# Sliding-window attention between two softmax-gated low-rank expert layers, with normalisation

A Trainium2 kernel in raw Bass for eight cores, and a series of changes to it. Each change is traced through the code, then its result is given.

Each core normalises 17 row tiles and runs a gated expert layer on them (`W1`, ReLU, logits, softmax, `V`, scaling, `U`). It then runs windowed attention over eight pairs of heads, the `Wo` product, and the expert layer again on 16 tiles. Python code builds one instruction list per engine, and each call but an inner `mm` returns a token (semaphore, count) that later calls pass to `p.wait`. SBUF tiles sit at fixed byte offsets that the phases reuse, and `Pool` objects hand out small buffers together with the tokens that free them. Most products rotate over PSUM banks whose `ended` token is awaited before reuse. DMAs on sync, scalar and gpsimd load, store and transpose tiles, and each adds 16 to a named semaphore.

## The inputs

The reference program's inputs, by name, type and shape, before any split over the cores:

~~~text
L0_attn_hidden_states: float32 [4, 4096, 2048]
L0_attn_Wq: float32 [2048, 2048]
L0_attn_Wk: float32 [2048, 2048]
L0_attn_Wv: float32 [2048, 2048]
L0_attn_Wo: float32 [2048, 2048]
L0_ffn_U: float32 [8, 2048, 64]
L0_ffn_V: float32 [8, 64, 2048]
L0_ffn_W1: float32 [2048, 2048]
L0_ffn_b1: float32 [2048]
L0_ffn_W2: float32 [2048, 8]
L0_ffn_b2: float32 [8]
~~~

## The kernel

This version passes the check below.

~~~python
from collections import deque
from contextlib import ExitStack
import numpy as np
import ml_dtypes
import concourse.bass as bass
import concourse.mybir as mybir
from concourse.bass_utils import run_bass_kernel_spmd
F32 = mybir.dt.float32
BF16 = mybir.dt.bfloat16
AF = mybir.ActivationFunctionType
ALU = mybir.AluOpType
AX = mybir.AxisListType
BF = ml_dtypes.bfloat16
D = 2048
NT = 17
NQ = 16
NEG = -1.0e30
EPS = 1e-5
QSCALE = float(128 ** -0.5)
BLOCKS = [[(0, 1), (1, 2), (3, 2)], [(5, 2), (7, 1)], [(8, 3)], [(11, 3)], [(14, 3)]]
GROUPS = [(0, 3), (3, 2), (5, 3), (8, 3), (11, 3), (14, 3)]
QGROUPS = [(0, 3), (3, 2), (5, 3), (8, 3), (11, 3), (14, 2)]
NG = 6
GROUP_OF = {t: g for g, (a, n) in enumerate(GROUPS) for t in range(a, a + n)}
PAIRS = 8
ENGS = ("sync", "scalar", "vector", "tensor", "gpsimd")
class Sem:
    __slots__ = ("h", "n")
    def __init__(self, h):
        self.h = h
        self.n = 0
class Prog:
    def __init__(self, nc, new_sem):
        self.nc = nc
        self.new_sem = new_sem
        self.queue = {e: [] for e in ENGS}
        self.waited = {e: {} for e in ENGS}
        self.done = {}
        self.before = {}
    def stage(self, name):
        for eng, short in (("vector", "dve"), ("scalar", "act"), ("tensor", "pe"),
                           ("gpsimd", "pool")):
            self.done[eng] = self.new_sem(f"{short}_{name}")
    def wait(self, eng, *tokens):
        for tok in tokens:
            if tok is None:
                continue
            sem, v = tok
            if v <= 0 or self.waited[eng].get(id(sem), 0) >= v:
                continue
            self.waited[eng][id(sem)] = v
            self.queue[eng].append(("wait", sem, v))
    def op(self, eng, fn, *tokens):
        self.wait(eng, self.before.get(eng), *tokens)
        sem = self.done[eng]
        sem.n += 1
        self.queue[eng].append(("op", fn, sem, 1))
        self.before[eng] = (sem, sem.n)
        return self.before[eng]
    def mm(self, fn, last=False):
        if not last:
            self.queue["tensor"].append(("op", fn, None, 0))
            return None
        sem = self.done["tensor"]
        sem.n += 1
        self.queue["tensor"].append(("op", fn, sem, 1))
        return (sem, sem.n)
    def dma(self, eng, sem, dst, src, *tokens):
        self.wait(eng, *tokens)
        sem.n += 16
        self.queue[eng].append(("op", lambda e: e.dma_start(dst, src), sem, 16))
        return (sem, sem.n)
    def dma_turn(self, sem, dst, src, *tokens):
        self.wait("sync", *tokens)
        sem.n += 16
        self.queue["sync"].append(("op", lambda e: e.dma_start_transpose(dst, src), sem, 16))
        return (sem, sem.n)
    def flush(self):
        with self.nc.Block() as blk:
            def body(lst):
                def run(e):
                    for kind, a, sem, v in lst:
                        if kind == "wait":
                            e.wait_ge(a.h, sem)
                        else:
                            ins = a(e)
                            if sem is not None:
                                ins.then_inc(sem.h, v)
                return run
            lists = {e: [(k, a, b, (c[0] if c else None)) for k, a, b, *c in self.queue[e]]
                     for e in ENGS}
            blk.sync(body(lists["sync"]))
            blk.scalar(body(lists["scalar"]))
            blk.vector(body(lists["vector"]))
            blk.tensor(body(lists["tensor"]))
            blk.gpsimd(body(lists["gpsimd"]))
class Pool:
    def __init__(self, buffers):
        self.free = deque((b, ()) for b in buffers)
    def take(self):
        return self.free.popleft()
    def give(self, b, *tokens):
        self.free.append((b, tokens))
class Banks:
    def __init__(self, handles):
        self.handles = handles
        self.ended = [None] * len(handles)
        self.at = 0
    def next(self):
        i = self.at
        self.at = (i + 1) % len(self.handles)
        return i, self.handles[i], self.ended[i]
def build_nc():
    nc = bass.Bass("TRN2", target_bir_lowering=False)
    dx = nc.dram_tensor("x", [NT * 128, D], F32, kind="ExternalInput")
    dw1 = nc.dram_tensor("w1", [D, D], F32, kind="ExternalInput")
    dwq = nc.dram_tensor("wq", [PAIRS * 128, 4096], F32, kind="ExternalInput")
    dwk = nc.dram_tensor("wk", [PAIRS * 128, 4096], F32, kind="ExternalInput")
    dwv = nc.dram_tensor("wv", [PAIRS * 128, 4096], F32, kind="ExternalInput")
    dwo = nc.dram_tensor("wo", [4 * 128, 8192], F32, kind="ExternalInput")
    dvf = nc.dram_tensor("vflat", [128, 8192], F32, kind="ExternalInput")
    duf = nc.dram_tensor("uflat", [128, 8192], F32, kind="ExternalInput")
    dw2 = nc.dram_tensor("w2p", [128, 128], F32, kind="ExternalInput")
    db1 = nc.dram_tensor("b1t", [128, 16], F32, kind="ExternalInput")
    db2 = nc.dram_tensor("b2b", [128, 8], F32, kind="ExternalInput")
    didb = nc.dram_tensor("d_idb", [128, 128], BF16, kind="ExternalInput")
    dy = nc.dram_tensor("y", [NQ * 128, D], F32, kind="ExternalOutput")
    x1d = nc.dram_tensor("x1d", [NQ * 128, D], F32, kind="Internal")
    x2d = nc.dram_tensor("x2d", [NQ * 128, D], F32, kind="Internal")
    xn2d = nc.dram_tensor("xn2d", [NT * 128, D], BF16, kind="Internal")
    od = nc.dram_tensor("od", [NQ * 128, D], BF16, kind="Internal")
    ctx = ExitStack()
    base = (nc.sbuf_base + 31) // 32 * 32
    def at(name, off, cols, dt):
        return nc.alloc_sbuf_tensor_at(name, [128, cols], dt, offset=base + off)
    def psum(name, cols):
        return ctx.enter_context(nc.psum_tensor(name, [128, cols], F32))
    sems = {}
    def S(name):
        if name not in sems:
            sems[name] = Sem(ctx.enter_context(nc.semaphore(name)))
        return sems[name]
    p = Prog(nc, S)
    def view(t, off, *dims):
        if isinstance(t, bass.AP):
            off += t.offset
            t = t.tensor
        return bass.AP(t, off, [[t.ap().ap[0][0], 128], *[list(d) for d in dims]])
    W1a = [at(f"W1a{e}", 4096 * e, D, BF16) for e in range(16)]
    Va = at("Va", 65536, 8192, BF16)
    Ua = at("Ua", 81920, 8192, BF16)
    Xa = [at(f"Xa{s}", 98304 + 8192 * s, D, F32) for s in range(7)]
    xnTa = at("xnTa", 155648, 6 * D, BF16)
    xna = [at(f"xna{s}", 180224 + 4096 * s, D, BF16) for s in range(5)]
    hTa = [at(f"hTa{s}", 200704 + 768 * s, 384, BF16) for s in range(3)]
    zta = [at(f"zta{s}", 203008 + 1024 * s, 512, BF16) for s in range(3)]
    zTa = [at(f"zTa{s}", 206080 + 1024 * s, 512, BF16) for s in range(4)]
    xn2T = at("xn2T", 0, NT * D, BF16)
    Praw = [at(f"Praw{s}", 73728 + 3072 * s, 768, F32) for s in range(2)]
    Pn = [at(f"Pn{s}", 79872 + 1536 * s, 768, BF16) for s in range(3)]
    PTs = [at(f"PTs{s}", 84480 + 1536 * s, 768, BF16) for s in range(4)]
    ost = [at(f"ost{s}", 90624 + 1536 * s, 768, BF16) for s in range(3)]
    slab = [122880, 98304]
    wkS = [at(f"wkS{s}", slab[s], 4096, BF16) for s in range(2)]
    wqS = [at(f"wqS{s}", slab[s] + 8192, 4096, BF16) for s in range(2)]
    wvS = [at(f"wvS{s}", slab[s] + 16384, 4096, BF16) for s in range(2)]
    kqv = [147456, 173056]
    Kb = [at(f"Kb{s}", kqv[s], 2 * NT * 128, BF16) for s in range(2)]
    Vb = [at(f"Vb{s}", kqv[s] + 8704, NT * 256, BF16) for s in range(2)]
    Qb = [at(f"Qb{s}", kqv[s] + 17408, 2 * NQ * 128, BF16) for s in range(2)]
    woff = [122880, 0, 16384, 32768]
    Wo = [at(f"Wo{s}", woff[s], 8192, BF16) for s in range(4)]
    Ob = at("Ob", 147456, 6 * D, BF16)
    xslots = [139264, 49152, 57344, 98304, 106496, 114688, 65536, 90112]
    Xc = [at(f"Xc{i}", o, D, F32) for i, o in enumerate(xslots)]
    W1c = [at(f"W1c{s}", o, 8192, BF16) for s, o in enumerate((73728, 122880, 0, 16384))]
    Vc = at("Vc", 147456, 8192, BF16)
    Uc = at("Uc", 32768, 8192, BF16)
    xnTc = at("xnTc", 173056, 6 * D, BF16)
    xnc = [at(f"xnc{s}", 197632 + 4096 * s, D, BF16) for s in range(2)]
    hTc = [at(f"hTc{s}", 205824 + 768 * s, 384, BF16) for s in range(3)]
    ztc = [at(f"ztc{s}", 163840 + 1024 * s, 512, BF16) for s in range(3)]
    zTc = [at(f"zTc{s}", 166912 + 1024 * s, 512, BF16) for s in range(4)]
    small = [210400]
    def tiny(name, cols, dt):
        size = cols * (4 if dt == F32 else 2)
        t = at(name, small[0], cols, dt)
        small[0] += (size + 31) // 32 * 32
        return t
    W2b = tiny("W2b", 128, BF16)
    b1T = tiny("b1T", 16, F32)
    B2b = tiny("B2b", 8, F32)
    idb = tiny("idb", 128, BF16)
    lnb = [tiny(f"lnb{s}", 32, F32) for s in range(4)]
    mhalf = tiny("mhalf", 1, F32)
    lgb = tiny("lgb", 40, F32)
    exb = tiny("exb", 40, F32)
    alb = [tiny(f"alb{s}", 40, F32) for s in range(2)]
    smb = tiny("smb", 15, F32)
    att = [tiny(f"att{s}", 8, F32) for s in range(2)]
    R = [psum(f"R{i}", 512) for i in range(4)]
    pX = psum("pX", 1024)
    pS = psum("pS", 1024)
    R.append(pX[:, 0:512])
    pL = pX[:, 512:1024]
    pT = pS.bitcast(BF16)
    Sb = [pS, pX]
    def rows(dram, r):
        return dram[r * 128:(r + 1) * 128, :]
    p.stage("first")
    cst = {}
    for name, dst, src in (("idb", idb, didb), ("b1t", b1T, db1), ("b2b", B2b, db2)):
        cst[name] = p.dma("scalar", S("c_" + name), dst[:, :], src[:, :])
    cst["mhalf"] = p.op("vector", lambda e: e.memset(mhalf[:, :], -0.5))
    tbank = {"at": 0, "ended": [None, None]}
    def transposes(src_cols, n, tokens):
        b = tbank["at"]
        tbank["at"] = 1 - b
        p.wait("tensor", tbank["ended"][b], cst["idb"], *tokens)
        tok = None
        for j in range(n):
            tok = p.mm(lambda e, b=b, j=j: e.transpose(
                pT[:, b * 1024 + j * 128: b * 1024 + (j + 1) * 128], src_cols(j), idb[:, :]),
                last=(j == n - 1))
        return b, tok
    ln_sets = Pool(lnb)
    class Norm:
        def __init__(self, xn_pool):
            self.xn = xn_pool
        def stats(self, x, token, minus=False):
            st, free = ln_sets.take()
            for j in range(4):
                p.op("vector", lambda e, j=j: e.bn_stats(
                    st[:, j * 6:j * 6 + 6], x[:, j * 512:(j + 1) * 512]), token, *free)
            p.op("vector", lambda e: e.bn_aggr(st[:, 24:26], st[:, 0:24]))
            if minus:
                p.op("vector", lambda e: e.tensor_scalar_mul(st[:, 27:28], st[:, 24:25], -1.0))
            var = p.op("vector", lambda e: e.tensor_scalar_add(st[:, 25:26], st[:, 25:26], EPS))
            return st, p.op("gpsimd", lambda e: e.tensor_tensor(
                st[:, 26:27], st[:, 25:26], mhalf[:, :], ALU.pow), var, cst["mhalf"])
        def shift(self, st, tok):
            return st, p.op("gpsimd", lambda e: e.tensor_tensor(
                st[:, 28:29], st[:, 27:28], st[:, 26:27], ALU.mult), tok)
        def apply(self, x, st_tok):
            st, stok = st_tok
            b, free = self.xn.take()
            tok = p.op("vector", lambda e: e.tensor_scalar(
                b[:, :], x[:, :], st[:, 24:25], st[:, 26:27], ALU.subtract, ALU.mult),
                stok, *free)
            ln_sets.give(st, tok)
            return b, tok
        def apply_act(self, x, st_tok):
            st, stok = st_tok
            b, free = self.xn.take()
            tok = p.op("scalar", lambda e: e.activation(
                b[:, :], x[:, :], AF.Identity, bias=st[:, 28:29], scale=st[:, 26:27]),
                stok, *free)
            ln_sets.give(st, tok)
            return b, tok
        def turn(self, b, tok, dst, place, tokens):
            for half in range(2):
                bank, done = transposes(
                    lambda j, half=half: b[:, (half * 8 + j) * 128:(half * 8 + j + 1) * 128],
                    8, [tok])
                o = place * D + half * 1024
                end = p.op("scalar", lambda e, o=o, bank=bank: e.copy(
                    dst[:, o:o + 1024], pT[:, bank * 1024:(bank + 1) * 1024]), done, *tokens)
                tbank["ended"][bank] = end
            self.xn.give(b, done)
            return end
        def turn_dma(self, sem, b, tok, dst, place, tokens):
            end = p.dma_turn(sem, view(dst, place * D, (128, 16), (1, 128)), b[:, :], tok, *tokens)
            self.xn.give(b, end)
            return end
    class Layer:
        def __init__(self, W1, W1tok, V, Vtok, U, Utok, xnT, hT, zt, zT, banks):
            self.W1, self.W1tok = W1, W1tok
            self.V, self.Vtok, self.U, self.Utok = V, Vtok, U, Utok
            self.xnT = xnT
            self.hT = Pool(hT)
            self.zt = Pool(zt)
            self.zT = Pool(zT)
            self.banks = banks
            self.late = deque()
            self.plg_ended = None
            self.lg_tok = None
            self.w1_done = {}
            self.v_done = {}
            self.al = {}
        def w1(self, blk, i0, n, place, e, xtokens):
            i, bank, ended = self.banks.next()
            w = n * 128
            p.wait("tensor", self.W1tok[e], ended, *xtokens)
            slot, off = self.W1(e)
            for c in range(16):
                tok = p.mm(lambda en, c=c: en.matmul(
                    bank[:, 0:w], slot[:, off + c * 128: off + (c + 1) * 128],
                    view(self.xnT, place * D + c * 128, (D, n), (1, 128)),
                    start=(c == 0), stop=(c == 15)), last=(c == 15))
            self.w1_done[(blk, e)] = tok
            self.logits(1)
            h, free = self.hT.take()
            relu = p.op("scalar", lambda en: en.activation(
                h[:, 0:w], bank[:, 0:w], AF.Relu, bias=b1T[:, e:e + 1]), tok, cst["b1t"], *free)
            self.banks.ended[i] = relu
            self.late.append((blk, i0, n, e, h, relu))
        def logits(self, keep):
            while len(self.late) > keep:
                self.logits_of(*self.late.popleft())
        def logits_of(self, blk, i0, n, e, h, relu):
            col = (blk % 2) * 40 + i0 * 8
            p.wait("tensor", relu, cst["w2p"], self.plg_ended)
            for t in range(n):
                tok = p.mm(lambda en, t=t: en.matmul(
                    pL[:, col + t * 8: col + t * 8 + 8], h[:, t * 128:(t + 1) * 128],
                    W2b[:, e * 8:(e + 1) * 8], start=(e == 0 and t == 0 and i0 == 0),
                    stop=(e == 15), skip_group_check=True), last=(t == n - 1))
            self.hT.give(h, tok)
            self.lg_tok = tok
        def softmax(self, blk, n):
            col = (blk % 2) * 40
            al = alb[blk % 2]
            m, s, r = smb[:, 0:n], smb[:, 5:5 + n], smb[:, 10:10 + n]
            three = lambda t, off=0: view(t, off, (8, n), (1, 8))
            wide = lambda off: view(smb, off, (1, n), (0, 8))
            got = p.op("vector", lambda e: e.tensor_add(
                three(lgb), three(pL, col), view(B2b, 0, (0, n), (1, 8))),
                self.lg_tok, cst["b2b"])
            self.plg_ended = got
            p.op("vector", lambda e: e.tensor_reduce(m, three(lgb), AX.X, ALU.max))
            sub = p.op("vector", lambda e: e.tensor_sub(three(lgb), three(lgb), wide(0)))
            ex = p.op("scalar", lambda e: e.activation(
                exb[:, 0:8 * n], lgb[:, 0:8 * n], AF.Exp), sub)
            p.op("vector", lambda e: e.tensor_reduce(s, three(exb), AX.X, ALU.add), ex)
            p.op("vector", lambda e: e.reciprocal(r, s))
            self.al[blk] = p.op("vector", lambda e: e.scalar_tensor_tensor(
                three(al), three(exb), 0.5, wide(10), ALU.mult, ALU.mult))
        def v(self, place):
            i, bank, ended = self.banks.next()
            p.wait("tensor", self.Vtok, ended)
            for c in range(16):
                o = place * D + c * 128
                tok = p.mm(lambda e, c=c, o=o: e.matmul(
                    bank[:, :], self.xnT[:, o:o + 128],
                    self.V[:, c * 512:(c + 1) * 512], start=(c == 0), stop=(c == 15)),
                    last=(c == 15))
            self.v_done[place] = tok
            return i, tok
        def z(self, blk, k, i, tok):
            bank = self.banks.handles[i]
            z, free = self.zt.take()
            al = alb[blk % 2]
            got = p.op("vector", lambda e: e.tensor_mul(
                view(z, 0, (64, 8), (1, 64)), view(bank, 0, (64, 8), (1, 64)),
                view(al, k * 8, (1, 8), (0, 64))), tok, self.al[blk], *free)
            self.banks.ended[i] = got
            return z, got
        def zturn(self, z, tok):
            zT, free = self.zT.take()
            end = p.dma_turn(S(zT.name), view(zT, 0, (128, 4), (1, 128)), z[:, :], tok, *free)
            self.zt.give(z, end)
            return zT, end
        def u(self, zT, tok, x):
            for cg in range(4):
                i, bank, ended = self.banks.next()
                p.wait("tensor", self.Utok, tok, ended)
                for kc in range(4):
                    done = p.mm(lambda e, kc=kc, bank=bank, cg=cg: e.matmul(
                        bank[:, :], zT[:, kc * 128:(kc + 1) * 128],
                        self.U[:, kc * D + cg * 512: kc * D + (cg + 1) * 512],
                        start=(kc == 0), stop=(kc == 3)), last=(kc == 3))
                xs = x[:, cg * 512:(cg + 1) * 512]
                add = p.op("vector", lambda e, xs=xs, bank=bank: e.tensor_add(
                    xs, xs, bank[:, :]), done)
                self.banks.ended[i] = add
            self.zT.give(zT, done)
            return add
        def vu(self, blk, places, xs, added, hooks, filler=None):
            n = len(places)
            zT = {}
            def hook(key):
                for f in hooks.pop(key, []):
                    f()
            def up(k):
                added(k, self.u(*zT[k], xs[k]))
                hook(("u", k))
            for k in range(n):
                i, tok = self.v(places[k])
                if k == 0:
                    self.logits(0)
                    self.softmax(blk, n)
                z = self.z(blk, k, i, tok)
                hook(("v", k))
                if k >= 3:
                    up(k - 3)
                zT[k] = self.zturn(*z)
            if filler:
                filler()
            for k in range(max(0, n - 3), n):
                up(k)
            assert not hooks, hooks
    banks5 = Banks(R)
    x_free = [()] * 7
    xa_tok = {}
    def xa(t):
        return Xa[t % 7]
    def load_x(t, eng, *more):
        xa_tok[t] = p.dma(eng, S(f"dxa{t % 7}_{eng}"), xa(t)[:, :], rows(dx, t), *x_free[t % 7], *more)
    for t in range(5):
        load_x(t, "sync")
    W1atok = []
    for e in range(16):
        W1atok.append(p.dma("gpsimd", S(f"w1a{e}"), W1a[e][:, :], rows(dw1, e)))
        if e == 0:
            cst["w2p"] = p.dma("gpsimd", S("c_w2p"), W2b[:, :], dw2[:, :])
    Vatok = p.dma("gpsimd", S("va"), Va[:, :], dvf[:, :])
    Uatok = p.dma("gpsimd", S("ua"), Ua[:, :], duf[:, :])
    for t in (5, 6):
        load_x(t, "sync", W1atok[14])
    first = Layer(lambda e: (W1a[e], 0), W1atok, Va, Vatok, Ua, Uatok, xnTa, hTa, zta, zTa, banks5)
    norm = Norm(Pool(xna))
    place = {t: t for t in range(5)}
    for i, t in enumerate(range(5, NT)):
        place[t] = i % 6
    before = {t: u for t in range(5, NT) for u in range(t) if place[u] == place[t]}
    stat, norm_b, xnT_tok = {}, {}, {}
    x_add, x1_tok, x_last = {}, {}, {}
    ln2_b, xn2_tok = {}, {}
    pending = []
    def flush_ln():
        while pending:
            pending.pop(0)()
    def ln1(t):
        stat[t] = norm.stats(xa(t), xa_tok[t])
        flush_ln()
        def apply():
            norm_b[t] = norm.apply(xa(t), stat[t])
        pending.append(apply)
    def ln1_half(t):
        stat[t] = norm.shift(*norm.stats(xa(t), xa_tok[t], minus=True))
        flush_ln()
    def ln1_act(t):
        norm_b[t] = norm.apply_act(xa(t), stat[t])
    def ln1_turn(t):
        if t not in norm_b:
            flush_ln()
        free = [first.v_done[place[t]]] if t in before else []
        if t < 5 or t == 7:
            xnT_tok[t] = norm.turn(*norm_b[t], xnTa, place[t], free)
        else:
            xnT_tok[t] = norm.turn_dma(S(f"tx{place[t]}"), *norm_b[t], xnTa, place[t], free)
    def ln2(t, then=None):
        stat[t] = norm.stats(xa(t), x_add[t])
        flush_ln()
        def apply():
            b, tok = norm.apply(xa(t), stat[t])
            ln2_b[t] = (b, tok)
            x_free[t % 7] = x_last[t] = (tok, x1_tok.get(t))
            if then:
                then()
        pending.append(apply)
    def ln2_store(t):
        if t not in ln2_b:
            flush_ln()
        b, tok = ln2_b[t]
        xn2_tok[t] = p.dma("sync", S(f"sxn{t % 5}"), rows(xn2d, t), b[:, :], tok)
        norm.xn.give(b, xn2_tok[t])
    def added_a(blk):
        t0 = BLOCKS[blk][0][0]
        def run(k, tok):
            t = t0 + k
            x_add[t] = tok
            if t < NQ:
                eng = "sync" if t < 14 else "gpsimd"
                x1_tok[t] = p.dma(eng, S(f"sx1{t % 7}_{eng}"), rows(x1d, t), xa(t)[:, :], tok)
        return run
    def tiles_a(blk):
        return range(BLOCKS[blk][0][0], BLOCKS[blk][-1][0] + BLOCKS[blk][-1][1])
    def w1a(blk, sub, e):
        t, n = BLOCKS[blk][sub]
        first.w1(blk, t - BLOCKS[blk][0][0], n, place[t], e, [xnT_tok[q] for q in range(t, t + n)])
    def call(f, *args):
        return lambda: f(*args)
    def vu_a(blk, hooks):
        ts = tiles_a(blk)
        filler = call(w1a, blk + 1, 0, 0) if blk + 1 < len(BLOCKS) else first_k
        first.vu(blk, [place[t] for t in ts], [xa(t) for t in ts], added_a(blk), hooks, filler)
    def at_hooks(pairs):
        hooks = {}
        for k, f in pairs:
            hooks.setdefault(k, []).append(f)
        return hooks
    def run_items(blk, items, hooks):
        for i, (sub, e) in enumerate(items):
            if i > 0 or blk == 0:
                w1a(blk, sub, e)
            for f in hooks.pop(i, []):
                f()
        assert not hooks, hooks
    for t in range(3):
        ln1(t)
        flush_ln()
    ln1_turn(0)
    ln1(3)
    flush_ln()
    items = [(0, 0), (0, 1), (0, 2)]
    items += [(1, e) for e in range(3)] + [(s, e) for e in (3, 4) for s in (0, 1)]
    items += [(2, e) for e in range(5)]
    items += [(s, e) for e in range(5, 16) for s in range(3)]
    hooks = at_hooks([(1, call(ln1_turn, 1)), (1, call(ln1, 4)), (1, flush_ln), (2, call(ln1_turn, 2)),
                      (7, call(ln1_turn, 3)), (9, call(ln1_turn, 4)),
                      (36, call(ln1, 5)), (39, call(ln1, 6)), (41, flush_ln)])
    run_items(0, items, hooks)
    vu_a(0, at_hooks([(("v", 1), call(ln1_turn, 5)), (("v", 2), call(ln1_turn, 6))]))
    def ln2_load(t, new):
        ln2(t, call(load_x, new, "gpsimd"))
    for t in range(3):
        ln2_load(t, 7 + t)
    flush_ln()
    items = [(s, e) for s in (0, 1) for e in range(16)]
    hooks = at_hooks([
        (4, call(ln2_store, 0)), (7, call(ln2_store, 1)), (9, call(ln2_store, 2)),
        (9, call(ln1_half, 7)), (10, call(ln2_load, 3, 10)), (10, flush_ln),
        (11, call(ln1_act, 7)), (11, call(ln1_half, 8)), (13, call(ln1_turn, 7)),
        (13, call(ln2_load, 4, 11)), (13, flush_ln), (17, call(ln1_act, 8)),
        (18, call(ln2_store, 3)), (20, call(ln1_turn, 8)), (22, call(ln1_half, 9)),
        (23, call(ln2_store, 4)), (26, call(ln1_act, 9)), (27, call(ln1_half, 10)),
        (29, call(ln1_turn, 9)), (31, call(ln1_act, 10))])
    run_items(1, items, hooks)
    vu_a(1, at_hooks([(("v", 1), call(ln1_turn, 10))]))
    slab_tok = {}
    def load_slab(name, pr, part, *tokens):
        s = pr % 2
        dst, src = {"k": (wkS, dwk), "q": (wqS, dwq), "v": (wvS, dwv)}[name]
        a, b = (0, 4096) if part is None else (part * 512, part * 512 + 512)
        if pr == 1:
            tokens += x_last[{"k": 14, "q": 15, "v": 16}[name]]
        slab_tok[(name, pr)] = p.dma("gpsimd", S(f"w{name}{s}"), dst[s][:, a:b],
                                     rows(src, pr)[:, a:b], *tokens)
    xn2T_tok = {}
    def load_xn2T(t, *tokens):
        xn2T_tok[GROUP_OF[t]] = [p.dma_turn(
            S(f"lxn{GROUP_OF[t]}"), view(xn2T, t * D, (128, 16), (1, 128)), rows(xn2d, t),
            xn2_tok[t], *tokens)]
    def turn_xn2(t, *tokens):
        if t not in ln2_b:
            flush_ln()
        b, tok = ln2_b[t]
        end = p.dma_turn(S(f"tx{place[t]}"), view(xn2T, t * D, (128, 16), (1, 128)), b[:, :],
                         tok, *tokens)
        xn2T_tok.setdefault(GROUP_OF[t], []).append(end)
        norm.xn.give(b, end)
    kq_end = {}
    q_end = {}
    v_end = {}
    proj_done = {}
    banks3 = Banks(R[:3])
    def proj(kind, pr, g, k, banks=banks3):
        s = pr % 2
        a, n = GROUPS[g] if kind != "q" else QGROUPS[g]
        w = n * 128
        i, bank, ended = banks.next()
        p.wait("tensor", slab_tok[(kind, pr)], *xn2T_tok[g], ended)
        if kind == "v":
            t = a + k
            for c in range(16):
                o = t * D + c * 128
                tok = p.mm(lambda e, c=c, o=o: e.matmul(
                    bank[:, 0:256], xn2T[:, o:o + 128],
                    wvS[s][:, c * 256:(c + 1) * 256], start=(c == 0), stop=(c == 15)),
                    last=(c == 15))
            end = p.op("scalar", lambda e: e.copy(
                Vb[s][:, t * 256:(t + 1) * 256], bank[:, 0:256]), tok)
            v_end[(pr, g)] = end
        else:
            wS = wkS[s] if kind == "k" else wqS[s]
            for c in range(16):
                tok = p.mm(lambda e, c=c: e.matmul(
                    bank[:, 0:w], wS[:, c * 256 + k * 128: c * 256 + (k + 1) * 128],
                    view(xn2T, a * D + c * 128, (D, n), (1, 128)),
                    start=(c == 0), stop=(c == 15)), last=(c == 15))
            if kind == "k":
                o = k * NT * 128 + a * 128
                end = p.op("scalar", lambda e: e.copy(Kb[s][:, o:o + w], bank[:, 0:w]), tok,
                           *(x_last[13] if pr == 0 else xn2T_tok[4] + xn2T_tok[5]))
                kq_end[(pr, g)] = end
            else:
                o = k * NQ * 128 + a * 128
                if (pr, g) == (0, 0):
                    end = p.op("scalar", lambda e: e.activation(
                        Qb[s][:, o:o + w], bank[:, 0:w], AF.Copy, scale=QSCALE), tok)
                else:
                    end = p.op("vector", lambda e: e.tensor_scalar_mul(
                        Qb[s][:, o:o + w], bank[:, 0:w], QSCALE), tok)
                q_end[(pr, g)] = end
        banks.ended[i] = end
        proj_done[(pr, g)] = tok
    def first_k():
        for k in range(2):
            proj("k", 0, 0, k, banks5)
    for blk in range(2, len(BLOCKS)):
        prev = list(tiles_a(blk - 1))
        nxt = [t for t in range(tiles_a(blk)[-1] + 1, min(tiles_a(blk)[-1] + 4, NT))]
        last_blk = blk == len(BLOCKS) - 1
        def free_then(t):
            ln2(t, call(load_x, t + 7, "gpsimd") if t + 7 < NT else None)
        def slab_part(name, t, part, blk=blk, e=0):
            load_slab(name, 0, part, *x_last[t], first.w1_done[(blk, e - 1)])
        pairs = []
        for i, t in enumerate(prev):
            pairs.append(((0, 0, 3)[i], call(free_then, t)))
            if t < 11:
                pairs.append((3 + 2 * i, call(ln2_store, t)))
        for i, t in enumerate(nxt):
            pairs.append(((5, 7, 9)[i], call(ln1, t)))
            pairs.append((9 + 2 * i, call(ln1_turn, t)))
        pairs.append((5 if last_blk else 10, flush_ln))
        if blk == len(BLOCKS) - 2:
            pairs += [(8 + i, lambda i=i: slab_part("k", 10, i, e=8 + i)) for i in range(8)]
        if last_blk:
            pairs += [(3 + i, lambda i=i: slab_part("q", 11, i, e=3 + i)) for i in range(8)]
            pairs += [(8 + i, lambda i=i: slab_part("v", 12, i, e=8 + i)) for i in range(8)]
            pairs += [(t + 2, lambda t=t: load_xn2T(t, first.w1_done[(blk, t)]))
                      for t in range(9)]
        run_items(blk, [(0, e) for e in range(16)], at_hooks(pairs))
        vu_a(blk, {})
        if last_blk:
            for t in (9, 10):
                load_xn2T(t, first.w1_done[(blk, 15)])
            for t in (11, 12, 13):
                turn_xn2(t, first.w1_done[(blk, 15)])
    last_v = first.v_done[place[16]]
    p.stage("attention")
    ln2(14)
    ln2(15)
    flush_ln()
    events = {}
    slot = [0]
    S_ended = [[tbank["ended"][1 - tbank["at"]]], [banks5.ended[4], first.plg_ended]]
    O_ended = [banks5.ended[3]]
    banks3.ended = banks5.ended[:3]
    banks3.at = banks5.at % 3
    ost_store = [None] * 3
    ost_tok = {}
    pn_free = [None] * 3
    pt_read = [None] * 4
    for b in range(3):
        p.op("vector", lambda e, b=b: e.memset(Pn[b][:, :], 0.0))
    units = [0]
    last_unit = {}
    def unit(pr, t):
        s = pr % 2
        u = units[0]
        units[0] += 1
        b = u % 2
        j0 = 1 if t == 0 else 0
        c0 = j0 * 128
        w = 384 - c0
        g_k = GROUP_OF[t + 1]
        a = att[b]
        kept = {}
        def scores():
            bank = Sb[b]
            p.wait("tensor", *[kq_end[(pr, g)] for g in range(g_k + 1)], q_end[(pr, GROUP_OF[t])],
                   *S_ended[b])
            key = (t - 1) * 128 + c0
            for h in range(2):
                tok = p.mm(lambda e, h=h: e.matmul(
                    bank[:, h * 512 + c0: h * 512 + 384],
                    Qb[s][:, h * NQ * 128 + t * 128: h * NQ * 128 + (t + 1) * 128],
                    Kb[s][:, h * NT * 128 + key: h * NT * 128 + key + w],
                    start=True, stop=True), last=(h == 1))
            p.op("vector", lambda e: e.memset(
                bass.AP(bank, 320, [[1024, 64], [512, 2], [1, 64]]), NEG), tok)
            if j0 == 0:
                p.op("vector", lambda e: e.memset(
                    bass.AP(bank, 64 * 1024, [[1024, 64], [512, 2], [1, 64]]), NEG), tok)
            mx = p.op("vector", lambda e: e.reduce_max(
                a[:, 0:2], view(bank, c0, (512, 2), (1, w)), AX.X, negate=True), tok)
            for h in range(2):
                ex = p.op("scalar", lambda e, h=h: e.activation(
                    Praw[b][:, h * 384 + c0:(h + 1) * 384],
                    bank[:, h * 512 + c0: h * 512 + 384], AF.Exp, bias=a[:, h:h + 1],
                    accum_out=a[:, 2 + h:3 + h]), mx)
            kept["ex"] = ex
            S_ended[b] = [ex]
        def weights():
            p.op("vector", lambda e: e.reciprocal(a[:, 4:6], a[:, 2:4]), kept["ex"])
            for h in range(2):
                kept["nm"] = p.op("vector", lambda e, h=h: e.tensor_scalar_mul(
                    Pn[u % 3][:, h * 384 + c0:(h + 1) * 384],
                    Praw[b][:, h * 384 + c0:(h + 1) * 384], a[:, 4 + h:5 + h]), pn_free[u % 3])
        def turn():
            d = u % 4
            kept["pt"] = pn_free[u % 3] = p.dma_turn(
                S(f"pt{d}"), view(PTs[d], 0, (128, 6), (1, 128)), Pn[u % 3][:, :], kept["nm"],
                pt_read[d])
        def values():
            p.wait("tensor", kept["pt"], O_ended[0], *[v_end[(pr, g)] for g in range(g_k + 1)])
            for h in range(2):
                for j in range(j0, 3):
                    o = (t - 1 + j) * 256 + h * 128
                    tok = p.mm(lambda e, h=h, j=j, o=o: e.matmul(
                        R[3][:, h * 128:(h + 1) * 128], Vb[s][:, o:o + 128],
                        PTs[u % 4][:, (h * 3 + j) * 128:(h * 3 + j + 1) * 128],
                        start=(j == j0), stop=(j == 2)), last=(h == 1 and j == 2))
            pt_read[u % 4] = tok
            last_unit[pr] = tok
            g = GROUP_OF[t]
            a, n = QGROUPS[g]
            o = (pr * NG + g) % 3
            O_ended[0] = p.op("vector", lambda e: e.tensor_copy(
                ost[o][:, (t - a) * 256:(t - a + 1) * 256], R[3][:, 0:256]), tok, ost_store[o])
            if t == a + n - 1:
                dst = bass.AP(od, a * 128 * D + 2 * pr * 128,
                              [[D, 128], [128 * D, n], [1, 256]])
                ost_store[o] = p.dma("sync", S(f"so{o}"), dst,
                                     view(ost[o], 0, (256, n), (1, 256)), O_ended[0])
                ost_tok.setdefault(g, []).append(ost_store[o])
        return scores, weights, turn, values
    def between():
        for f in events.pop(slot[0], []):
            f()
        slot[0] += 1
    def plan(k, f):
        events.setdefault(k, []).append(f)
    def start_unit(k, pr, t):
        scores, weights, turn, values = unit(pr, t)
        def weigh():
            weights()
            turn()
        plan(k + 7, values)
        plan(k + 1, weigh)
        plan(k, scores)
    ready_after = [(0, 2), (2, 4), (4, 7), (7, 10), (10, 13), (13, 16)]
    def next_units(pr, g, k):
        for i, t in enumerate(range(*ready_after[g])):
            start_unit(k + 2 * i, pr, t)
    wo_tok = [None] * 4
    def load_wo(cg, part, *tokens):
        a = part * 1024
        wo_tok[cg] = p.dma("gpsimd", S(f"wo{cg}"), Wo[cg][:, a:a + 1024],
                           rows(dwo, cg)[:, a:a + 1024], *tokens)
    x_ready = {}
    o_tok = {}
    o_ended = [None, None]
    wo_done = {}
    def load_x1(t, eng, *tokens):
        x_ready[t] = p.dma(eng, S(f"dxc{t % 8}_{eng}"), Xc[t % 8][:, :], rows(x1d, t), x1_tok[t], *tokens)
    def load_o(t, eng):
        g = GROUP_OF[t]
        place = (g % 2) * 3 + t - QGROUPS[g][0]
        o_tok[t] = p.dma(eng, S(f"lo{place}_{eng}"), Ob[:, place * D:(place + 1) * D], rows(od, t),
                         o_ended[g % 2], *ost_tok[g])
    def early_o(t):
        o_ended[0] = o_ended[1] = last_unit[PAIRS - 2]
        load_o(t, "gpsimd")
    parts_due = deque()
    for pr in range(PAIRS):
        assert not parts_due
        if pr < PAIRS - 1:
            parts_due.extend((q, pr + 1, i) for i in range(8) for q in "kqv")
        for g in range(NG):
            if pr == PAIRS - 1 and g in (0, 2, 3, 5):
                parts_due.extend(({0: 0, 2: 1, 3: 2, 5: 3}[g], i) for i in range(8))
            work = [("k", 0), ("k", 1), ("q", 0), ("q", 1)]
            work += [("v", k) for k in range(GROUPS[g][1])]
            for n, (kind, k) in enumerate(work):
                if (kind, pr, g) != ("k", 0, 0):
                    proj(kind, pr, g, k)
                if pr < PAIRS - 1 and g > 0 and n % 2 == 0:
                    for q in range(2 if n == 0 else 1):
                        if parts_due:
                            load_slab(*parts_due.popleft(), proj_done[(pr, g)])
                if pr == PAIRS - 1 and parts_due:
                    load_wo(*parts_due.popleft(), proj_done[(pr, g)])
                if pr == 0 and g == 0:
                    if n == 3:
                        ln2(16)
                        flush_ln()
                        turn_xn2(14, last_v)
                    if n == 5:
                        turn_xn2(15, last_v)
                    if n == 6:
                        turn_xn2(16, last_v)
                between()
            next_units(pr, g, slot[0])
            if pr == PAIRS - 1 and g == 1:
                for t in range(3):
                    plan(slot[0] + 9 + 3 * t, call(early_o, t))
                plan(slot[0] + 18, call(load_x1, 0, "gpsimd", proj_done[(PAIRS - 2, NG - 1)]))
            if pr == PAIRS - 1 and g == 2:
                for t in (3, 4):
                    plan(slot[0] + 14 + 3 * (t - 3), call(early_o, t))
    p.stage("output")
    end7 = proj_done[(PAIRS - 1, NG - 1)]
    load_x1(1, "sync", proj_done[(PAIRS - 1, 4)])
    for t in range(2, 7):
        load_x1(t, "sync", end7)
    x2_add = {}
    x2_tok = {}
    def wo_piece(t, cg):
        g = GROUP_OF[t]
        i, bank, ended = banks3.next()
        p.wait("tensor", wo_tok[cg], o_tok[t], ended)
        place = (g % 2) * 3 + t - QGROUPS[g][0]
        for h in range(16):
            o = place * D + h * 128
            tok = p.mm(lambda e, h=h, o=o: e.matmul(
                bank[:, :], Ob[:, o:o + 128], Wo[cg][:, h * 512:(h + 1) * 512],
                start=(h == 0), stop=(h == 15)), last=(h == 15))
        xs = Xc[t % 8][:, cg * 512:(cg + 1) * 512]
        x2_add[t] = p.op("vector", lambda e: e.tensor_add(xs, xs, bank[:, :]), tok, x_ready[t])
        banks3.ended[i] = x2_add[t]
        wo_done[cg] = o_ended[g % 2] = tok
    def store_x2(t):
        x2_tok[t] = p.dma("sync", S(f"sx2{t % 8}"), rows(x2d, t), Xc[t % 8][:, :], x2_add[t])
        load_x1(t + 8, "gpsimd", x2_tok[t])
    W1ctok = [None] * 16
    def load_w1c(s, *tokens):
        src = bass.AP(dw1, s * 512 * D, [[D, 128], [128 * D, 4], [1, D]])
        tok = p.dma("gpsimd", S(f"w1c{s}"), view(W1c[s], 0, (D, 4), (1, D)), src, *tokens)
        for e in range(4 * s, 4 * s + 4):
            W1ctok[e] = tok
    while parts_due:
        load_wo(*parts_due.popleft())
    for cg in range(4):
        for t in range(3):
            wo_piece(t, cg)
            between()
    while events:
        between()
    attn_end = [last_unit[PAIRS - 1], *[x for x in ost_store]]
    load_x1(7, "sync", *attn_end)
    load_w1c(0, *attn_end)
    for t in (5, 6, 7):
        load_o(t, "scalar")
    for t in range(3):
        store_x2(t)
    for t in range(3, 11):
        g = GROUP_OF[t]
        if t == QGROUPS[g][0] and g > 1:
            for q in range(QGROUPS[g + 1][0], sum(QGROUPS[g + 1])):
                load_o(q, "scalar")
        for cg in range(4):
            wo_piece(t, cg)
        if t < 8:
            store_x2(t)
    for t in (14, 15):
        load_o(t, "scalar")
    norm_c = Norm(Pool(xnc))
    tbank["ended"] = [S_ended[0][0]] * 2
    norm_c_b, xnTc_tok = {}, {}
    ORDER = [3, 4, 5, 0, 2, 1]
    place_c = {}
    for i, g in enumerate(ORDER):
        for k in range(QGROUPS[g][1]):
            place_c[QGROUPS[g][0] + k] = (i % 2) * 3 + k
    v_done_c = {}
    def ln3(t):
        x = Xc[slot_c[t]]
        st = norm_c.stats(x, x2_add[t])
        flush_ln()
        def apply():
            norm_c_b[t] = norm_c.apply(x, st)
        pending.append(apply)
    def ln3_turn(t):
        if t not in norm_c_b:
            flush_ln()
        free = [v_done_c.get(place_c[t])]
        if 8 <= t < 11:
            xnTc_tok[t] = norm_c.turn(*norm_c_b[t], xnTc, place_c[t], free)
        else:
            xnTc_tok[t] = norm_c.turn_dma(S(f"tc{place_c[t]}"), *norm_c_b[t], xnTc, place_c[t], free)
    slot_c = {t: t % 8 for t in range(8, NQ)}
    hooks = at_hooks([(0, call(ln3, 8)), (1, call(ln3, 9)), (3, call(ln3_turn, 8)),
                      (4, call(ln3, 10)), (6, call(ln3_turn, 9)), (8, call(ln3_turn, 10))])
    n = 0
    for cg in range(4):
        for t in range(11, NQ):
            wo_piece(t, cg)
            for f in hooks.pop(n, []):
                f()
            n += 1
        if cg < 3:
            load_w1c(cg + 1, wo_done[cg])
    Vctok = p.dma("gpsimd", S("vc"), Vc[:, :], dvf[:, :], *o_ended)
    Uctok = p.dma("gpsimd", S("uc"), Uc[:, :], duf[:, :], wo_done[3])
    p.stage("last")
    final = Layer(lambda e: (W1c[e // 4], (e % 4) * D), W1ctok, Vc, Vctok, Uc, Uctok,
                  xnTc, hTc, ztc, zTc, banks5)
    final.v_done = v_done_c
    banks5.ended = [*banks3.ended, O_ended[0], S_ended[1][0]]
    final.plg_ended = S_ended[1][0]
    y_tok = []
    successor = {8: 0, 9: 1, 10: 2, 11: 5, 12: 6, 13: 7, 14: 3, 15: 4}
    def qtiles(g):
        return range(QGROUPS[g][0], sum(QGROUPS[g]))
    def done_c(g):
        def run(k, tok):
            t = QGROUPS[g][0] + k
            s = slot_c[t]
            y = p.dma("sync", S(f"sy{s}"), rows(dy, t), Xc[s][:, :], tok)
            y_tok.append(y)
            if t in successor:
                q = successor[t]
                slot_c[q] = s
                x2_add[q] = p.dma("gpsimd", S(f"dxc{s}_gpsimd"), Xc[s][:, :], rows(x2d, q), x2_tok[q], y)
        return run
    def w1c(i, e):
        ts = list(qtiles(ORDER[i]))
        final.w1(i, 0, len(ts), place_c[ts[0]], e, [xnTc_tok[t] for t in ts])
    for i, g in enumerate(ORDER):
        ts = list(qtiles(g))
        nxt = list(qtiles(ORDER[i + 1])) if i + 1 < NG else []
        first_at = 1 if i < 2 else 5
        pairs = []
        for k, t in enumerate(nxt):
            pairs.append((first_at + 2 * k, call(ln3, t)))
            pairs.append((first_at + 3 + 2 * k + (len(ts) == 2) * (1 + k), call(ln3_turn, t)))
        hooks = at_hooks(pairs)
        for e in range(16):
            if i == 0 or e > 0:
                w1c(i, e)
            for f in hooks.pop(e, []):
                f()
        assert not hooks, hooks
        final.vu(i, [place_c[t] for t in ts], [Xc[slot_c[t]] for t in ts], done_c(g), {},
                 call(w1c, i + 1, 0) if i + 1 < NG else None)
    p.wait("sync", *y_tok)
    p.flush()
    ctx.close()
    return nc
def _host_inputs(L0_attn_hidden_states, L0_attn_Wq, L0_attn_Wk, L0_attn_Wv,
                 L0_attn_Wo, L0_ffn_U, L0_ffn_V, L0_ffn_W1, L0_ffn_b1,
                 L0_ffn_W2, L0_ffn_b2):
    x = np.asarray(L0_attn_hidden_states, dtype=np.float32)
    def by_columns(w, n):
        w = np.asarray(w, dtype=np.float32).reshape(-1, 128, w.shape[1] // n, n)
        return np.ascontiguousarray(w.transpose(2, 1, 0, 3)).reshape(w.shape[2] * 128, -1)
    w1 = by_columns(L0_ffn_W1, 128)
    wq = by_columns(L0_attn_Wq, 256)
    wk = by_columns(L0_attn_Wk, 256)
    wv = by_columns(L0_attn_Wv, 256)
    wo = by_columns(L0_attn_Wo, 512)
    U = np.asarray(L0_ffn_U, dtype=np.float32)
    V = np.asarray(L0_ffn_V, dtype=np.float32)
    vflat = by_columns(V.transpose(2, 0, 1).reshape(D, 512), 512)
    uflat = by_columns(U.transpose(0, 2, 1).reshape(512, D), D)
    W2 = np.asarray(L0_ffn_W2, dtype=np.float32)
    w2p = np.ascontiguousarray(
        W2.reshape(16, 128, 8).transpose(1, 0, 2).reshape(128, 128))
    b1t = np.ascontiguousarray(np.asarray(L0_ffn_b1, np.float32).reshape(16, 128).T)
    b2b = np.ascontiguousarray(
        np.broadcast_to(np.asarray(L0_ffn_b2, np.float32), (128, 8)))
    idb = np.eye(128, dtype=BF)
    shared = dict(w1=w1, wq=wq, wk=wk, wv=wv, wo=wo, vflat=vflat, uflat=uflat,
                  w2p=w2p, b1t=b1t, b2b=b2b, d_idb=idb)
    in_maps = []
    for core in range(8):
        b, half = core // 2, core % 2
        xc = x[b, 0:2176] if half == 0 else x[b, 1920:4096][::-1]
        m = dict(shared)
        m["x"] = np.ascontiguousarray(xc)
        in_maps.append(m)
    return in_maps
_NC_CACHE = {}
def kernel(**inputs):
    in_maps = _host_inputs(**inputs)
    if "nc" not in _NC_CACHE:
        _NC_CACHE["nc"] = build_nc()
    nc = _NC_CACHE["nc"]
    res = run_bass_kernel_spmd(nc, in_maps, core_ids=list(range(8)))
    y = np.empty((4, 4096, D), dtype=np.float32)
    for core in range(8):
        b, half = core // 2, core % 2
        part = res.results[core]["y"]
        y[b, half * 2048:(half + 1) * 2048] = part if half == 0 else part[::-1]
    return y
~~~

## The check

Each version is built for the chip and then run in the instruction-level simulator with its race detector on. The run must end, and the outputs must be finite and agree with the reference within bounds. A version can fail by a data race (a PSUM bank conflict among them), a semaphore race, a deadlock, NaN or inf, wrong values, a read of memory that it has not written, or a refusal by the build. The simulator fills memory that was never written with NaN and refuses most reads of bytes that still belong to an earlier tile.

## Change 1, to the kernel above

~~~diff
--- before.py
+++ after.py
@@ -153,8 +153,8 @@
     xnTa = at("xnTa", 155648, 6 * D, BF16)
     xna = [at(f"xna{s}", 180224 + 4096 * s, D, BF16) for s in range(5)]
     hTa = [at(f"hTa{s}", 200704 + 768 * s, 384, BF16) for s in range(3)]
-    zta = [at(f"zta{s}", 203008 + 1024 * s, 512, BF16) for s in range(3)]
-    zTa = [at(f"zTa{s}", 206080 + 1024 * s, 512, BF16) for s in range(4)]
+    zta = [at(f"zta{s}", 203008 + 1024 * s, 512, BF16) for s in range(2)]
+    zTa = [at(f"zTa{s}", 205056 + 1024 * s, 512, BF16) for s in range(3)]
     xn2T = at("xn2T", 0, NT * D, BF16)
     Praw = [at(f"Praw{s}", 73728 + 3072 * s, 768, F32) for s in range(2)]
     Pn = [at(f"Pn{s}", 79872 + 1536 * s, 768, BF16) for s in range(3)]
@@ -179,8 +179,8 @@
     xnTc = at("xnTc", 173056, 6 * D, BF16)
     xnc = [at(f"xnc{s}", 197632 + 4096 * s, D, BF16) for s in range(2)]
     hTc = [at(f"hTc{s}", 205824 + 768 * s, 384, BF16) for s in range(3)]
-    ztc = [at(f"ztc{s}", 163840 + 1024 * s, 512, BF16) for s in range(3)]
-    zTc = [at(f"zTc{s}", 166912 + 1024 * s, 512, BF16) for s in range(4)]
+    ztc = [at(f"ztc{s}", 208128 + 1024 * s, 512, BF16) for s in range(2)]
+    zTc = [at(f"zTc{s}", 163840 + 1024 * s, 512, BF16) for s in range(3)]
     small = [210400]
     def tiny(name, cols, dt):
         size = cols * (4 if dt == F32 else 2)
~~~

The change cuts `zta` and `ztc` to two buffers and `zTa` and `zTc` to three, and gives `zTa`, `ztc` and `zTc` new offsets. Two things are to be checked: whether `vu` never holds more than three `zT` buffers at once in a five-tile block, and whether `ztc` and `zTc` at their new offsets share no bytes with `hTc`, `Vc`, `W2b` or a still-read `Ob`.

In `vu`, iteration `k` calls `self.z`, then `up(k - 3)` when `k >= 3`, and only then `self.zturn`. `u` gives a `zT` back and `zturn` takes one. Iterations 0 to 2 take three, iteration 3 returns the first before taking, iteration 4 returns the second, and the last loop returns the remaining three. Five tiles therefore hold at most three. `z` takes one `zt` and the same iteration's `zturn` gives it back with the transpose's token, which the next user awaits through `*free`, so two suffice.

`hTc` ends at 205824 + 3 * 768 = 208128, where `ztc` starts. `ztc` ends at 210176, below `W2b` at 210400. `Vc` ends at 147456 + 16384 = 163840, and `zTc` covers 163840 to 166912, inside place 4 of `Ob`. The readers of `Ob` are `wo_piece` matmuls. A `zTc` write waits for `z`, which waits for a `v` product. That product waits for `Vctok`, whose load waits for `*o_ended`, the last `wo_piece` tokens. Every shared byte is written after its last read.

Verdict: it passes the check.

Result: the version passed the check.

## Change 2, to the kernel above

~~~diff
--- before.py
+++ after.py
@@ -907,9 +907,6 @@
                 slot_c[q] = s
                 x2_add[q] = p.dma("gpsimd", S(f"dxc{s}_gpsimd"), Xc[s][:, :], rows(x2d, q), x2_tok[q], y)
         return run
-    def w1c(i, e):
-        ts = list(qtiles(ORDER[i]))
-        final.w1(i, 0, len(ts), place_c[ts[0]], e, [xnTc_tok[t] for t in ts])
     for i, g in enumerate(ORDER):
         ts = list(qtiles(g))
         nxt = list(qtiles(ORDER[i + 1])) if i + 1 < NG else []
@@ -920,13 +917,11 @@
             pairs.append((first_at + 3 + 2 * k + (len(ts) == 2) * (1 + k), call(ln3_turn, t)))
         hooks = at_hooks(pairs)
         for e in range(16):
-            if i == 0 or e > 0:
-                w1c(i, e)
+            final.w1(i, 0, len(ts), place_c[ts[0]], e, [xnTc_tok[t] for t in ts])
             for f in hooks.pop(e, []):
                 f()
         assert not hooks, hooks
-        final.vu(i, [place_c[t] for t in ts], [Xc[slot_c[t]] for t in ts], done_c(g), {},
-                 call(w1c, i + 1, 0) if i + 1 < NG else None)
+        final.vu(i, [place_c[t] for t in ts], [Xc[slot_c[t]] for t in ts], done_c(g), {})
     p.wait("sync", *y_tok)
     p.flush()
     ctx.close()
~~~

The change removes the `w1c` filler from the last layer's `vu`, so each group's `e == 0` product is issued after the previous group's `u` products. Two things are to be checked: whether every group still issues `final.w1` once for each `e` with its `xnTc_tok` entries already recorded, and whether the `start` matmul at `e == 0` clears `pL` only after `softmax` has read the previous group's logits.

`for e in range(16)` now calls `final.w1` unconditionally, so a group issues it 16 times. The next group's `ln3_turn` calls are hooks of the current loop, at `first_at + 3 + 2 * k` plus `1 + k` when the current group has two tiles. The largest position is 5 + 3 + 4 + 3 = 15, and `assert not hooks` confirms that all have run. Tiles 8 to 10 are turned at steps 3, 6 and 8 of the `Wo` loop. Every `xnTc_tok` entry exists before its group's `e == 0`.

`w1` calls `self.logits(1)` before it appends, so the logits of `e == 0` are issued inside the call for `e == 2`. By then the previous `vu` has run `self.logits(0)` and `softmax` at `k == 0`, which sets `self.plg_ended = got`, the vector add that reads `pL`. `logits_of` waits for `self.plg_ended` before its `start` matmul, so the clear follows the read. `pL` is the second 512-column half of `pX`, a bank of its own, so the clear leaves the bits of `R[4]` alone.

Verdict: it passes the check.

Result: the version passed the check.

## Change 3, to the kernel above

~~~diff
--- before.py
+++ after.py
@@ -128,6 +128,10 @@
     x1d = nc.dram_tensor("x1d", [NQ * 128, D], F32, kind="Internal")
     x2d = nc.dram_tensor("x2d", [NQ * 128, D], F32, kind="Internal")
     xn2d = nc.dram_tensor("xn2d", [NT * 128, D], BF16, kind="Internal")
+    w1b = nc.dram_tensor("w1b", [D, D], BF16, kind="Internal")
+    vb = nc.dram_tensor("vb", [128, 8192], BF16, kind="Internal")
+    ub = nc.dram_tensor("ub", [128, 8192], BF16, kind="Internal")
+    wob = nc.dram_tensor("wob", [4 * 128, 8192], BF16, kind="Internal")
     od = nc.dram_tensor("od", [NQ * 128, D], BF16, kind="Internal")
     ctx = ExitStack()
     base = (nc.sbuf_base + 31) // 32 * 32
@@ -512,6 +516,13 @@
                       (36, call(ln1, 5)), (39, call(ln1, 6)), (41, flush_ln)])
     run_items(0, items, hooks)
     vu_a(0, at_hooks([(("v", 1), call(ln1_turn, 5)), (("v", 2), call(ln1_turn, 6))]))
+    copy_tok = {}
+    def copy_w1(e):
+        copy_tok["w1"] = p.dma("scalar", S("w1b"), rows(w1b, e), W1a[e][:, :], W1atok[e])
+    def copy_vu(i):
+        dst, src, tok = ((vb, Va, Vatok), (ub, Ua, Uatok))[i // 4]
+        a = (i % 4) * 2048
+        copy_tok["vu"] = p.dma("scalar", S("vub"), dst[:, a:a + 2048], src[:, a:a + 2048], tok)
     def ln2_load(t, new):
         ln2(t, call(load_x, new, "gpsimd"))
     for t in range(3):
@@ -525,7 +536,8 @@
         (13, call(ln2_load, 4, 11)), (13, flush_ln), (17, call(ln1_act, 8)),
         (18, call(ln2_store, 3)), (20, call(ln1_turn, 8)), (22, call(ln1_half, 9)),
         (23, call(ln2_store, 4)), (26, call(ln1_act, 9)), (27, call(ln1_half, 10)),
-        (29, call(ln1_turn, 9)), (31, call(ln1_act, 10))])
+        (29, call(ln1_turn, 9)), (31, call(ln1_act, 10))]
+        + [(3 + 4 * i - i // 7, call(copy_vu, i)) for i in range(8)])
     run_items(1, items, hooks)
     vu_a(1, at_hooks([(("v", 1), call(ln1_turn, 10))]))
     slab_tok = {}
@@ -541,13 +553,13 @@
     def load_xn2T(t, *tokens):
         xn2T_tok[GROUP_OF[t]] = [p.dma_turn(
             S(f"lxn{GROUP_OF[t]}"), view(xn2T, t * D, (128, 16), (1, 128)), rows(xn2d, t),
-            xn2_tok[t], *tokens)]
+            xn2_tok[t], *copy_tok.values(), *tokens)]
     def turn_xn2(t, *tokens):
         if t not in ln2_b:
             flush_ln()
         b, tok = ln2_b[t]
         end = p.dma_turn(S(f"tx{place[t]}"), view(xn2T, t * D, (128, 16), (1, 128)), b[:, :],
-                         tok, *tokens)
+                         tok, copy_tok["w1"], copy_tok["vu"], *tokens)
         xn2T_tok.setdefault(GROUP_OF[t], []).append(end)
         norm.xn.give(b, end)
     kq_end = {}
@@ -615,6 +627,8 @@
             pairs.append(((5, 7, 9)[i], call(ln1, t)))
             pairs.append((9 + 2 * i, call(ln1_turn, t)))
         pairs.append((5 if last_blk else 10, flush_ln))
+        if blk in (2, 3):
+            pairs += [(2 * i + 1, call(copy_w1, 8 * (blk - 2) + i)) for i in range(8)]
         if blk == len(BLOCKS) - 2:
             pairs += [(8 + i, lambda i=i: slab_part("k", 10, i, e=8 + i)) for i in range(8)]
         if last_blk:
@@ -644,6 +658,8 @@
     ost_tok = {}
     pn_free = [None] * 3
     pt_read = [None] * 4
+    p.wait("vector", copy_tok["vu"])
+    p.wait("scalar", copy_tok["vu"])
     for b in range(3):
         p.op("vector", lambda e, b=b: e.memset(Pn[b][:, :], 0.0))
     units = [0]
@@ -737,10 +753,15 @@
         for i, t in enumerate(range(*ready_after[g])):
             start_unit(k + 2 * i, pr, t)
     wo_tok = [None] * 4
+    wo_casts = deque((cg, part) for cg in range(4) for part in range(8))
+    def cast_wo(cg, part, *tokens):
+        a = part * 1024
+        copy_tok["wo"] = p.dma("gpsimd", S("wob"), rows(wob, cg)[:, a:a + 1024],
+                               rows(dwo, cg)[:, a:a + 1024], *tokens)
     def load_wo(cg, part, *tokens):
         a = part * 1024
         wo_tok[cg] = p.dma("gpsimd", S(f"wo{cg}"), Wo[cg][:, a:a + 1024],
-                           rows(dwo, cg)[:, a:a + 1024], *tokens)
+                           rows(wob, cg)[:, a:a + 1024], copy_tok["wo"], *tokens)
     x_ready = {}
     o_tok = {}
     o_ended = [None, None]
@@ -772,6 +793,8 @@
                     for q in range(2 if n == 0 else 1):
                         if parts_due:
                             load_slab(*parts_due.popleft(), proj_done[(pr, g)])
+                if pr < PAIRS - 1 and g == 0 and n < 5 and wo_casts:
+                    cast_wo(*wo_casts.popleft(), proj_done[(pr, g)])
                 if pr == PAIRS - 1 and parts_due:
                     load_wo(*parts_due.popleft(), proj_done[(pr, g)])
                 if pr == 0 and g == 0:
@@ -818,8 +841,9 @@
         load_x1(t + 8, "gpsimd", x2_tok[t])
     W1ctok = [None] * 16
     def load_w1c(s, *tokens):
-        src = bass.AP(dw1, s * 512 * D, [[D, 128], [128 * D, 4], [1, D]])
-        tok = p.dma("gpsimd", S(f"w1c{s}"), view(W1c[s], 0, (D, 4), (1, D)), src, *tokens)
+        src = bass.AP(w1b, s * 512 * D, [[D, 128], [128 * D, 4], [1, D]])
+        tok = p.dma("gpsimd", S(f"w1c{s}"), view(W1c[s], 0, (D, 4), (1, D)), src, copy_tok["w1"],
+                    *tokens)
         for e in range(4 * s, 4 * s + 4):
             W1ctok[e] = tok
     while parts_due:
@@ -868,10 +892,7 @@
         if t not in norm_c_b:
             flush_ln()
         free = [v_done_c.get(place_c[t])]
-        if 8 <= t < 11:
-            xnTc_tok[t] = norm_c.turn(*norm_c_b[t], xnTc, place_c[t], free)
-        else:
-            xnTc_tok[t] = norm_c.turn_dma(S(f"tc{place_c[t]}"), *norm_c_b[t], xnTc, place_c[t], free)
+        xnTc_tok[t] = norm_c.turn_dma(S(f"tc{place_c[t]}"), *norm_c_b[t], xnTc, place_c[t], free)
     slot_c = {t: t % 8 for t in range(8, NQ)}
     hooks = at_hooks([(0, call(ln3, 8)), (1, call(ln3, 9)), (3, call(ln3_turn, 8)),
                       (4, call(ln3, 10)), (6, call(ln3_turn, 9)), (8, call(ln3_turn, 10))])
@@ -884,8 +905,8 @@
             n += 1
         if cg < 3:
             load_w1c(cg + 1, wo_done[cg])
-    Vctok = p.dma("gpsimd", S("vc"), Vc[:, :], dvf[:, :], *o_ended)
-    Uctok = p.dma("gpsimd", S("uc"), Uc[:, :], duf[:, :], wo_done[3])
+    Vctok = p.dma("gpsimd", S("vc"), Vc[:, :], vb[:, :], copy_tok["vu"], *o_ended)
+    Uctok = p.dma("gpsimd", S("uc"), Uc[:, :], ub[:, :], copy_tok["vu"], wo_done[3])
     p.stage("last")
     final = Layer(lambda e: (W1c[e // 4], (e % 4) * D), W1ctok, Vc, Vctok, Uc, Uctok,
                   xnTc, hTc, ztc, zTc, banks5)
@@ -900,7 +921,7 @@
         def run(k, tok):
             t = QGROUPS[g][0] + k
             s = slot_c[t]
-            y = p.dma("sync", S(f"sy{s}"), rows(dy, t), Xc[s][:, :], tok)
+            y = p.dma("sync", S(f"sx2{s}"), rows(dy, t), Xc[s][:, :], tok)
             y_tok.append(y)
             if t in successor:
                 q = successor[t]
~~~

The change keeps bf16 weight copies in DRAM for later reloads, turns tiles 8 to 10 by DMA, and counts `y` stores on `sx2`. Two things are to be checked: whether all writes over `W1a`, `Va` and `Ua` by `xn2T`, `Praw`, `Pn`, `PTs` and `ost` follow the copies' reads, and whether each wait on `w1b`, `vub`, `wob` and `sx2` admits only its intended DMAs' completion.

`xn2T` covers bytes 0 to 69632, and `Praw` through `ost` cover 73728 to 95232. Block 1 issues all 8 `copy_vu` calls, and blocks 2 and 3 issue all 16 `copy_w1` calls. The first `load_xn2T` comes in block 4. `load_xn2T` and `turn_xn2` make sync wait for both copies, and the `PTs` transposes are queued on sync behind those waits. Vector, which writes `Pn` and `ost`, and scalar, which writes `Praw`, each get `p.wait(..., copy_tok["vu"])` before the first such write. All overwrites follow the copies. The DMA turns of tiles 8 to 10 write `xnTc` over `Kb[1]` and `Vb[1]`, and sync has awaited `last_unit[7]` in `load_x1(7, "sync", *attn_end)` before them.

Every wait on `w1b` is for 16 * 16 = 256 and every wait on `vub` for 128, their final counts. Six pairs issue five casts and the seventh two, so `load_wo` in the eighth waits for `wob` at its final 512. On `sx2`, `load_x1(t + 8, ...)` awaits 16 before refilling the slot. The first `y` store, which needs that refill, makes 32; the successor's reload awaits 32, and the second store makes 48. Each count is complete before the next DMA on that semaphore starts.

Verdict: it passes the check.

Result: the version passed the check.

## Change 4, on top of change 3

~~~diff
--- before.py
+++ after.py
@@ -559,7 +559,7 @@
             flush_ln()
         b, tok = ln2_b[t]
         end = p.dma_turn(S(f"tx{place[t]}"), view(xn2T, t * D, (128, 16), (1, 128)), b[:, :],
-                         tok, copy_tok["w1"], copy_tok["vu"], *tokens)
+                         tok, *copy_tok.values(), *tokens)
         xn2T_tok.setdefault(GROUP_OF[t], []).append(end)
         norm.xn.give(b, end)
     kq_end = {}
~~~

The change makes `turn_xn2` wait on every token held in `copy_tok` at the time of the call, instead of on `w1` and `vu` alone. Two things are to be checked: whether no later `cast_wo` can raise `wob` while `turn_xn2` waits for an earlier count, and whether the casts awaited on `sync` can finish without anything queued behind that wait.

In pair 0, group 0, steps `n` = 0 to 3 each run `cast_wo`, and the call at `n == 3` stands before `turn_xn2(14, last_v)`. `copy_tok["wo"]` is then `wob` at 4 * 16 = 64, so sync waits for 64. Step `n == 4` queues a fifth cast on gpsimd, which adds 16 more. That cast waits for `proj_done[(0, 0)]`, the `v` product of tile 0, which needs the `v` slab, `xn2T_tok[0]` and a free bank. Tile 14 belongs to group 5, so none of these stands behind the sync wait. All five casts can be in flight together. The Trainium skill, "DMA: Bandwidth & Descriptors", states that engines finish independently, so a later DMA's increments can fill an earlier count. The 64 may include the fifth cast's.

The four awaited casts need only group 0 products, fed by loads queued earlier on sync and gpsimd, so the wait does end.

`turn_xn2` touches no byte of `wob`, so a chip would lose no data. The ambiguous count is still a semaphore race.

Verdict: it fails with a semaphore race.

Result: the version failed with a semaphore race.

~~~text
SemaphoreRace: Pool (I-21373) increments semaphore 177:wob from 64 to 80 and is not ordered after SP (I-325)'s wait for it >= 64, which can be met by Pool (I-21363) (incremented it to 16), Pool (I-21364) (incremented it to 32), Pool (I-21366) (incremented it to 48), Pool (I-21368) (incremented it to 64) and also by Pool (I-21364) (incremented it to 32), Pool (I-21366) (incremented it to 48), Pool (I-21368) (incremented it to 64) and this update: on hardware the wait may pass after either.
~~~
